# Finer scheduling of the feed-forward weight quantisation on VectorE, with the matching ScalarE cast slots

A Trainium2 kernel in raw Bass, reviewed for correctness before it was run.

## The reference

~~~python
import numpy as np
import jax
import jax.numpy as jnp
def _softmax(x, axis=-1):
    return jax.nn.softmax(x, axis=axis)
def _gelu(x):
    return jax.nn.gelu(x, approximate=True)
def _silu(x):
    return jax.nn.silu(x)
def _sigmoid(x):
    return jax.nn.sigmoid(x)
def _layernorm(x, axis=-1, eps=1e-05):
    m = jnp.mean(x, axis=axis, keepdims=True)
    v = jnp.var(x, axis=axis, keepdims=True)
    return (x - m) / jnp.sqrt(v + eps)
def _scatter_add(tgt, idx, src, axis=0):
    return tgt.at[idx].add(src)
def _segment_sum(src, seg, n):
    return jax.ops.segment_sum(src, seg, n)
kernel_name = 'mk_xattn_ffn_d1_seqx_r4_017173'
def setup_inputs(seed: int=0):
    np.random.seed(seed)
    _w = jnp.asarray
    def _rec_inputs():
        import jax
        import jax.numpy as jnp
        _rk = jax.random.key(seed)
        x = 7.22e-05 + 1 * jax.random.normal(jax.random.fold_in(_rk, 1), (16, 256, 256), jnp.float32)
        _lenS = 256 - jax.random.randint(jax.random.fold_in(_rk, 7), (16,), 0, max(1, 256 // 4) + 1, jnp.int32)
        _lenS2 = 256 - jax.random.randint(jax.random.fold_in(_rk, 8), (16,), 0, max(1, 256 // 4) + 1, jnp.int32)
        _ctx_1024P = jax.random.normal(jax.random.fold_in(_rk, 11), (16, 16, 256), jnp.float32)
        _ctx_1024c = jax.random.dirichlet(jax.random.fold_in(_rk, 511), 0.3 * jnp.ones((16,), jnp.float32), (16, 256))
        _ctx_1024t = jnp.einsum('bsk,bkd->bsd', _ctx_1024c, _ctx_1024P)
        _ctx_1024t = _ctx_1024t * jax.lax.rsqrt(jnp.mean(jnp.square(_ctx_1024t)) + 1e-12) * 0.953939
        ctx_1024 = 4.13588e-05 + 0.999923 * (_ctx_1024t + 0.3 * jax.random.normal(jax.random.fold_in(_rk, 611), (16, 256, 256), jnp.float32))
        return (x, ctx_1024)
    x, ctx_1024 = _rec_inputs()
    def _L0_xattn_setup():
        import jax, jax.numpy as jnp
        import numpy as np
        from jax import lax
        NUM_HEADS = 16
        DIM = 256
        BATCH = 4
        SEQ = 512
        key = jax.random.key(seed)
        ks = jax.random.split(key, 12)
        f32 = jnp.float32
        q = jax.random.normal(ks[0], (BATCH, SEQ, DIM), dtype=f32)
        k = jax.random.normal(ks[1], (BATCH, SEQ, DIM), dtype=f32)
        v = jax.random.normal(ks[2], (BATCH, SEQ, DIM), dtype=f32)
        lim = 1.0 / np.sqrt(DIM)
        Wi = jax.random.uniform(ks[3], (DIM, DIM), minval=-lim, maxval=lim, dtype=f32)
        bi = jax.random.uniform(ks[4], (DIM,), minval=-lim, maxval=lim, dtype=f32)
        Wg = jax.random.uniform(ks[5], (DIM, DIM), minval=-lim, maxval=lim, dtype=f32)
        bg = jax.random.uniform(ks[6], (DIM,), minval=-lim, maxval=lim, dtype=f32)
        Wo = jax.random.uniform(ks[7], (DIM, DIM), minval=-lim, maxval=lim, dtype=f32)
        bo = jax.random.uniform(ks[8], (DIM,), minval=-lim, maxval=lim, dtype=f32)
        A = jax.random.normal(ks[9], (DIM, DIM), dtype=f32) * 0.1
        Bm = jax.random.normal(ks[10], (DIM, DIM), dtype=f32) * 0.1
        decay = jnp.full((1, NUM_HEADS, 1), 0.9, dtype=f32)
        return dict(q=q, k=k, v=v, Wi=Wi, bi=bi, Wg=Wg, bg=bg, A=A, Bm=Bm, Wo=Wo, bo=bo, decay=decay)
    _L0_xattn_all = _L0_xattn_setup()
    _L0_xattn_in = {k: v for k, v in _L0_xattn_all.items() if k in ('Wi', 'bi', 'Wg', 'bg', 'A', 'Bm', 'Wo', 'bo', 'decay')}
    del _L0_xattn_all
    def _L0_ffn_setup():
        import jax, jax.numpy as jnp
        import numpy as np
        HIDDEN = 256
        INNER = 1024
        def _weight_quant(w):
            scale = 1.0 / jnp.clip(jnp.mean(jnp.abs(w)), 1e-05)
            wq = jnp.clip(jnp.round(w * scale), -1.0, 1.0) / scale
            return w + jax.lax.stop_gradient(wq - w)
        def _act_quant(x):
            scale = 127.0 / jnp.clip(jnp.max(jnp.abs(x), axis=-1, keepdims=True), 1e-05)
            xq = jnp.clip(jnp.round(x * scale), -128.0, 127.0) / scale
            return x + jax.lax.stop_gradient(xq - x)
        def _bitlinear(x, w):
            return jnp.einsum('bsi,oi->bso', _act_quant(x), _weight_quant(w))
        key = jax.random.key(seed)
        k0, k1, k2, k3 = jax.random.split(key, 4)
        x = jax.random.normal(k0, (4, 512, HIDDEN), dtype=jnp.float32)
        w_gate = jax.random.normal(k1, (INNER, HIDDEN), dtype=jnp.float32) / np.sqrt(HIDDEN)
        w_up = jax.random.normal(k2, (INNER, HIDDEN), dtype=jnp.float32) / np.sqrt(HIDDEN)
        w_down = jax.random.normal(k3, (HIDDEN, INNER), dtype=jnp.float32) / np.sqrt(INNER)
        return {'x': x, 'w_gate': w_gate, 'w_up': w_up, 'w_down': w_down}
    _L0_ffn_all = _L0_ffn_setup()
    _L0_ffn_in = {k: v for k, v in _L0_ffn_all.items() if k in ('w_gate', 'w_up', 'w_down')}
    del _L0_ffn_all
    return {'x': x, 'ctx_1024': ctx_1024, 'L0_xattn_Wi': _L0_xattn_in['Wi'], 'L0_xattn_bi': _L0_xattn_in['bi'], 'L0_xattn_Wg': _L0_xattn_in['Wg'], 'L0_xattn_bg': _L0_xattn_in['bg'], 'L0_xattn_A': _L0_xattn_in['A'], 'L0_xattn_Bm': _L0_xattn_in['Bm'], 'L0_xattn_Wo': _L0_xattn_in['Wo'], 'L0_xattn_bo': _L0_xattn_in['bo'], 'L0_xattn_decay': _L0_xattn_in['decay'], 'L0_ffn_w_gate': _L0_ffn_in['w_gate'], 'L0_ffn_w_up': _L0_ffn_in['w_up'], 'L0_ffn_w_down': _L0_ffn_in['w_down']}
def reference(x, ctx_1024, L0_xattn_Wi, L0_xattn_bi, L0_xattn_Wg, L0_xattn_bg, L0_xattn_A, L0_xattn_Bm, L0_xattn_Wo, L0_xattn_bo, L0_xattn_decay, L0_ffn_w_gate, L0_ffn_w_up, L0_ffn_w_down):
    import jax
    import jax.numpy as jnp
    def _L0_xattn_ref(q, k, v, Wi, bi, Wg, bg, A, Bm, Wo, bo, decay):
        import jax, jax.numpy as jnp
        import numpy as np
        from jax import lax
        NUM_HEADS = 16
        DIM = 256
        BATCH = 4
        SEQ = 512
        B, S, D = q.shape
        H = decay.shape[1]
        hd = D // H
        qh = jnp.moveaxis(q.reshape(B, S, H, hd), 1, 0)
        kh = jnp.moveaxis(k.reshape(B, S, H, hd), 1, 0)
        vh = jnp.moveaxis(v.reshape(B, S, H, hd), 1, 0)
        def step(carry, xs):
            r, state = carry
            qt, kt, vt = xs
            r = decay * r + kt * vt
            retained = (qt * r).reshape(B, D)
            inp = retained @ Wi.T + bi
            gate = jax.nn.sigmoid(inp @ Wg.T + bg)
            blended = gate * state + (1.0 - gate) * inp
            state = jnp.tanh(blended @ A.T + inp @ Bm.T)
            out = state @ Wo.T + bo
            return ((r, state), out)
        r0 = jnp.zeros((B, H, hd), dtype=q.dtype)
        s0 = jnp.zeros((B, D), dtype=q.dtype)
        _, outs = lax.scan(step, (r0, s0), (qh, kh, vh))
        return jnp.moveaxis(outs, 0, 1)
    def _L0_ffn_ref(x, w_gate, w_up, w_down):
        import jax, jax.numpy as jnp
        import numpy as np
        HIDDEN = 256
        INNER = 1024
        def _weight_quant(w):
            scale = 1.0 / jnp.clip(jnp.mean(jnp.abs(w)), 1e-05)
            wq = jnp.clip(jnp.round(w * scale), -1.0, 1.0) / scale
            return w + jax.lax.stop_gradient(wq - w)
        def _act_quant(x):
            scale = 127.0 / jnp.clip(jnp.max(jnp.abs(x), axis=-1, keepdims=True), 1e-05)
            xq = jnp.clip(jnp.round(x * scale), -128.0, 127.0) / scale
            return x + jax.lax.stop_gradient(xq - x)
        def _bitlinear(x, w):
            return jnp.einsum('bsi,oi->bso', _act_quant(x), _weight_quant(w))
        gate = jax.nn.silu(_bitlinear(x, w_gate))
        up = _bitlinear(x, w_up)
        return _bitlinear(gate * up, w_down)
    x = x + _L0_xattn_ref(_layernorm(x, axis=-1), ctx_1024, ctx_1024, L0_xattn_Wi, L0_xattn_bi, L0_xattn_Wg, L0_xattn_bg, L0_xattn_A, L0_xattn_Bm, L0_xattn_Wo, L0_xattn_bo, L0_xattn_decay)
    x = x + _L0_ffn_ref(_layernorm(x, axis=-1), L0_ffn_w_gate, L0_ffn_w_up, L0_ffn_w_down)
    return x
_drawn_inputs = setup_inputs
def setup_inputs(seed=0):
    import zlib
    import numpy as np
    out = dict(_drawn_inputs(seed))
    spreads = {'L0_xattn_decay': (0.8999999761581421, 0.2)}
    factors = {'L0_xattn_bi': 25.561, 'L0_xattn_bg': 38.838}
    for name, (base, spread) in spreads.items():
        noise = np.random.default_rng([zlib.crc32(name.encode()), seed]).standard_normal(out[name].shape)
        drawn = base * np.exp(spread * noise) if base else spread * noise
        out[name] = jnp.asarray(drawn.astype(out[name].dtype))
    for name, factor in factors.items():
        out[name] = (out[name] * factor).astype(out[name].dtype)
    return out
~~~

## The kernel before

This version passed the check below.

Parts that the change does not touch are left out, as marked.

~~~python
from contextlib import ExitStack
import concourse.bass as bass
from concourse import mybir
F32 = mybir.dt.float32
BF16 = mybir.dt.bfloat16
F16 = mybir.dt.float16
ALU = mybir.AluOpType
ACT = mybir.ActivationFunctionType
AX = mybir.AxisListType
P = 128
BATCH, SEQ, DIM, INNER = 16, 256, 256, 1024
STEPS = P // BATCH
TILES = SEQ // STEPS
KB = DIM // P
JB = INNER // P
HALF = INNER // 2
QUARTER = INNER // 4
LAST = STEPS - 1
LN_EPS = 1e-5
CLIP = 1e-5
QMAX = 127.0
KEPT_UNIT = 4096.0
A_PARTS = 3
SILU_PARTS = ((0,), (1,), (2, 3))
MAX_PARTS = ((0,), (1,), (2, 3))
MAGIC = 12582912.0
F16_MAGIC = 1536.0
F16_BITS = 0x6600
MAGIC_16 = MAGIC + F16_BITS
DOWN_BLOCKS = ((), (), (0,), (), (1, 2, 3, 4, 5, 6, 7))
KEPT_ON_VECTOR = 3
UNROLLED = 4
SUM_AT = ((-1, 4), (-1, 6), (0, 0), (0, 2), (0, 5), (0, 6))
TOTAL_AT = ((0, 0), (0, 3), (0, 7))
QUANTISE_AT = ((0, 2), (0, 3), (0, 6), (0, 7), (1, 1), (1, 3))
CAST_AT = ((0, 4), (0, 7), (1, 0), (1, 2), (1, 4), (1, 7))
FIRST_PHASE, FIRST_STEADY, FIRST_DRAINING, END_PHASE = -3, 5, TILES - 3, TILES + 3
def gated_recurrence_ffn(nc, x, ctx_t, wi, bi, wg, bg, a, bm, wo, bo, decay, w_gate, w_up, w_down, out):
    with ExitStack() as stack:
        def sb(name, shape, dt=F32):
            return stack.enter_context(nc.sbuf_tensor(name, shape, dt))
        def pair(name, shape, dt=F32):
            return [sb(f"{name}{n}", shape, dt) for n in range(2)]
        def bank(name, dt=F32):
            return stack.enter_context(nc.psum_tensor(name, [P, 2048 // (4 if dt == F32 else 2)], dt))
        def sem(name):
            return stack.enter_context(nc.semaphore(name))
        def sems(name, n):
            return [sem(f"{name}{k}") for k in range(n)]
        wi_sb, wg_sb, a_sb, bm_sb, wo_sb = (sb(n, [P, KB, DIM]) for n in ("wi_sb", "wg_sb", "a_sb", "bm_sb", "wo_sb"))
        bi_sb, bg_sb, decay_sb = (sb(n, [P, KB]) for n in ("bi_sb", "bg_sb", "decay_sb"))
        bo_sb = sb("bo_sb", [P, DIM])
        a_part = [sb(f"a_part{n}", [P, KB, DIM], BF16) for n in range(A_PARTS)]
        a_rest = [sb(f"a_rest{n}", [P, KB, DIM]) for n in range(A_PARTS)]
        w_f32 = [sb(f"w_f32_{m}", [P, 2 * INNER]) for m in range(3)]
        w_q = [sb(f"w_q_{m}", [P, 2 * INNER], BF16) for m in range(3)]
        wgate_q, wup_q = (w_q[m][:, :].rearrange("p (k n) -> p k n", k=KB) for m in range(2))
        wdown_q = w_q[2][:, :].rearrange("p (j n) -> p j n", j=JB)
        abs_junk = sb("abs_junk", [P, INNER])
        w_abs_sum = sb("w_abs_sum", [P, 2 * 3])
        w_total, w_mean, w_scale = (sb(n, [P, 3]) for n in ("w_total", "w_mean", "w_scale"))
        ident = sb("ident", [P, P])
        ident_f16 = sb("ident_f16", [P, P], F16)
        minus_half, eps = sb("minus_half", [P, 1]), sb("eps", [P, 1])
        ones = sb("ones", [P, DIM])
        decay_mask = sb("decay_mask", [P, KB, BATCH, STEPS + 1])
        x_in = pair("x_in", [P, DIM])
        ctx_in = pair("ctx_in", [P, KB, BATCH, STEPS])
        scan_in = sb("scan_in", [P, KB, BATCH, STEPS + 1])
        r_run = sb("r_run", [P, KB, BATCH, STEPS + 1])
        stats1, mv1, var1, rstd1 = sb("stats1", [P, 6]), sb("mv1", [P, 2]), sb("var1", [P, 1]), sb("rstd1", [P, 1])
        xn = sb("xn", [P, DIM])
        ret = sb("ret", [P, KB, STEPS, BATCH])
        inp = sb("inp", [P, KB, P])
        gate = sb("gate", [P, KB, STEPS, BATCH])
        scaled_gate = pair("scaled_gate", [P, KB, STEPS, BATCH])
        cand = sb("cand", [P, KB, P])
        kept = sb("kept", [P, KB, BATCH])
        kept_hi, kept_lo = sb("kept_hi", [P, KB, BATCH], F16), sb("kept_lo", [P, KB, BATCH], F16)
        state = pair("state", [P, KB, STEPS, BATCH])
        x_res = pair("x_res", [P, DIM])
        x2 = pair("x2", [P, DIM])
        stats_seen = sb("stats_seen", [P, 1])
        stats2, mv2, var2, rstd2 = sb("stats2", [P, 6]), sb("mv2", [P, 2]), sb("var2", [P, 1]), sb("rstd2", [P, 1])
        y = sb("y", [P, DIM])
        y_max, y_step, y_scale = sb("y_max", [P, 1]), sb("y_step", [P, 1]), sb("y_scale", [P, 1])
        y_round = sb("y_round", [P, DIM])
        yq_t = sb("yq_t", [P, KB, P], BF16)
        gu_step = pair("gu_step", [P, 2])
        sig = sb("sig", [P, INNER])
        h = sb("h", [P, INNER])
        h_max = sb("h_max", [P, len(MAX_PARTS)])
        h_top, h_clip, h_inv, h_scale = (sb(n, [P, 1]) for n in ("h_top", "h_clip", "h_inv", "h_scale"))
        d_step = pair("d_step", [P, 1])
        h_round = sb("h_round", [P, INNER])
        hq_t = sb("hq_t", [P, JB, P], BF16)
        x_out = pair("x_out", [P, DIM])
        z_bank = [bank(f"z_bank{n}") for n in range(2)]
        front, down_bank = bank("front"), bank("down_bank")
        g_bank, u_bank = [bank(f"g_bank{n}") for n in range(2)], [bank(f"u_bank{n}") for n in range(2)]
        z = [zb[:, 0:DIM].rearrange("p (k t b) -> p k t b", k=KB, b=BATCH) for zb in z_bank]
        xn_t = front[:, 0:DIM].rearrange("p (k t b) -> p k t b", k=KB, b=BATCH)
        inp_ps = front[:, DIM:2 * DIM].rearrange("p (k n) -> p k n", k=KB)
        gate_ps = front[:, 0:DIM].rearrange("p (k n) -> p k n", k=KB)
        h_t = front[:, :].bitcast(F16).rearrange("p (j n) -> p j n", j=JB)
        wo_ps = [zb[:, DIM:2 * DIM] for zb in z_bank]
        y_t = g_bank[0][:, :].bitcast(F16)[:, 0:DIM].rearrange("p (k n) -> p k n", k=KB)
        down_ps = down_bank[:, 0:DIM]
        def w_half(matrices, m, half):
            return matrices[m][:, half * INNER:(half + 1) * INNER]
        def low_half(rounded):
            return rounded[:, :].bitcast(F16).rearrange("p (n two) -> p n two", two=2)[:, :, 0]
        attn_w = sems("attn_w", 5)
        decay_loaded, small_w = sem("decay_loaded"), sem("small_w")
        ffn_w = sems("ffn_w", 3)
        x_loaded, ctx_loaded, res_loaded, stored = (sems(n, 2) for n in ("x_loaded", "ctx_loaded", "res_loaded", "stored"))
        pool_const, ident_zero, ident_done, mask_zero, mask_done, state_zero = (
            sem(n) for n in ("pool_const", "ident_zero", "ident_done", "mask_zero", "mask_done", "state_zero"))
        a_scaled, a_part_done, a_rest_done = sem("a_scaled"), sem("a_part_done"), sem("a_rest_done")
        w_summed, w_totalled, w_joined, w_meaned, w_scaled, w_rounded, w_clamped, w_ready = (
            sem(n) for n in ("w_summed", "w_totalled", "w_joined", "w_meaned", "w_scaled", "w_rounded", "w_clamped", "w_ready"))
        squared, carried, scanned = sem("squared"), sem("carried"), sem("scanned")
        stats1_done, mv1_done, var1_done, rstd1_done, xn_done = (
# ... lines 124 to 141 left out
        def active(tile):
            base, off = tile
            return not isinstance(base, int) or 0 <= base + off < TILES
        def after(eng, semaphore, tile, back_by=0):
            base, off = tile
            count = base + (off + 1 - back_by)
            if isinstance(count, int):
                count = min(count, TILES)
            if not isinstance(count, int) or count > 0:
                eng.wait_ge(semaphore, count)
        def after_dma(eng, pair_of_sems, tile, back_by=0):
            base, off = tile
            off -= back_by
            count = base * 8 + ((off - off % 2) * 8 + 16)
            if not isinstance(count, int) or count > 0:
                eng.wait_ge(pair_of_sems[off % 2], count)
        def phases(eng, phase):
# ... lines 159 to 172 left out
        def kept_parts(eng, ops, tile, s):
            ops.tensor_tensor(kept[:, :, :], state_before(eng, tile, s), scaled_gate[tile[1] % 2][:, :, s, :],
                              ALU.mult).then_inc(kept_done[s], 1)
            after(eng, kept_done[s], tile)
            after(eng, hi_done[s], tile)
# ... lines 178 to 180 left out
        def _(sp):
# ... lines 182 to 189 left out
            def phase(base, off):
                early, now, stored_tile = (base, off + 3), (base, off), (base, off - 3)
                if active(early):
                    load_front(early)
                if isinstance(base, int) and off == FIRST_PHASE:
                    sp.dma_start(decay_sb[:, :], decay).then_inc(decay_loaded, 16)
                if isinstance(base, int) and off == FIRST_PHASE + 2:
                    for m, src in enumerate((w_gate, w_up, w_down)):
                        sp.dma_start(w_f32[m][:, :], src).then_inc(ffn_w[m], 16)
                if isinstance(base, int) and off == FIRST_PHASE + 1:
                    sp.dma_start(bi_sb[:, :], bi).then_inc(small_w, 16)
                    sp.dma_start(bg_sb[:, :], bg).then_inc(small_w, 16)
                    sp.dma_start(bo_sb[:, :], bo.to_broadcast([P, DIM])).then_inc(small_w, 16)
                if active(now):
                    after(sp, x2_done, now, 2)
# ... lines 205 to 213 left out
        def _(pool):
# ... lines 215 to 224 left out
            def reciprocal_root(rstd, var, mv, mv_ready, var_ready, rstd_ready, norm_read, tile):
                after(pool, mv_ready, tile)
                after(pool, norm_read, tile, 1)
                nc.gpsimd.tensor_tensor(var[:, :], mv[:, 1:2], eps[:, :], ALU.add).then_inc(var_ready, 1)
                after(pool, var_ready, tile)
                nc.gpsimd.tensor_tensor(rstd[:, :], var[:, :], minus_half[:, :], ALU.pow).then_inc(rstd_ready, 1)
            def phase(base, off):
                b = off % 2
                norm_tile, now, back_tile, h_tile = (base, off + 3), (base, off), (base, off - 1), (base, off - 2)
                for s in range(STEPS):
# ... lines 235 to 240 left out
                    if s == 4 and active(h_tile):
                        after(pool, x2_done, h_tile)
                        after_dma(pool, stored, h_tile, 2)
                        nc.gpsimd.tensor_tensor(x_out[b][:, :], x2[b][:, :], ones[:, :], ALU.mult).then_inc(x2_copied, 1)
                    if s == 6 and active(norm_tile):
                        reciprocal_root(rstd1, var1, mv1, mv1_done, var1_done, rstd1_done, xn_done, norm_tile)
                    if s == 7 and active(now):
                        after_dma(pool, res_loaded, now)
                        if isinstance(base, int) and off == 0:
                            pool.wait_ge(small_w, 48)
                        nc.gpsimd.tensor_tensor(x_res[b][:, :], x_res[b][:, :], bo_sb[:, :],
                                                ALU.add).then_inc(bo_added, 1)
            phases(pool, phase)
        @block.scalar
        def _(act):
            for n, (dst, src) in enumerate(((wi_sb, wi), (wg_sb, wg), (bm_sb, bm), (a_sb, a), (wo_sb, wo))):
                act.dma_start(dst[:, :, :].rearrange("p k n -> p (k n)"), src).then_inc(attn_w[n], 16)
            def sum_weights(piece):
                m, half = piece // 2, piece % 2
                act.wait_ge(ffn_w[m], 16)
                if piece:
                    act.wait_ge(w_summed, piece)
                nc.scalar.activation(abs_junk[:, :], w_half(w_f32, m, half), ACT.Abs,
                                     accum_out=w_abs_sum[:, piece:piece + 1]).then_inc(w_summed, 1)
            def cast_weights(piece):
                act.wait_ge(w_clamped, piece + 1)
                nc.scalar.activation(w_half(w_q, piece // 2, piece % 2), w_half(w_f32, piece // 2, piece % 2), ACT.Copy,
                                     bias=-MAGIC).then_inc(w_ready, 1)
            def sigmoid(tile, n, step):
                after(act, g_done[n], tile)
# ... lines 271 to 274 left out
            def phase(base, off):
                b = off % 2
                norm_tile, front_tile, now = (base, off + 3), (base, off + 1), (base, off)
                back_tile, h_tile = (base, off - 1), (base, off - 2)
                static = isinstance(base, int)
                for s in range(STEPS):
                    if active(now):
                        if s == 0:
                            after(act, wo_done, now, 2)
                        after(act, z_done[s], now)
                        nc.scalar.activation(state[b][:, :, s, :], z[b][:, :, s, :],
                                             ACT.Tanh).then_inc(state_done[s], 1)
                    if static and (off, s) in SUM_AT:
                        sum_weights(SUM_AT.index((off, s)))
                    if static and (off, s) in CAST_AT:
                        cast_weights(CAST_AT.index((off, s)))
                    if s == 0 and active(h_tile):
                        sigmoid(h_tile, 1, gu_step[b])
                    if s == 1 and active(front_tile):
                        if isinstance(base, int) and off == -1:
                            act.wait_ge(small_w, 48)
                        after(act, wi_done, front_tile)
                        after(act, cand_done, front_tile, 1)
                        after(act, bm_done, front_tile, 1)
                        nc.scalar.activation(inp[:, 0, :], inp_ps[:, 0, :], ACT.Identity, bias=bi_sb[:, 0:1])
                        nc.scalar.activation(inp[:, 1, :], inp_ps[:, 1, :], ACT.Identity,
                                             bias=bi_sb[:, 1:2]).then_inc(inp_done, 1)
                    if s == 2 and active(norm_tile):
                        after_dma(act, ctx_loaded, norm_tile)
                        after(act, scanned, norm_tile, 1)
                        nc.scalar.activation(scan_in[:, :, :, 1:STEPS + 1], ctx_in[1 - b][:, :, :, :],
                                             ACT.Square).then_inc(squared, 1)
                    if s == 3 and active(front_tile):
                        after(act, wg_done, front_tile)
                        after(act, cand_done, front_tile, 1)
                        after(act, scaled_gate_done, front_tile, 1)
                        g = gate[:, :, :, :].rearrange("p k t b -> p k (t b)")
                        nc.scalar.activation(g[:, 0, :], gate_ps[:, 0, :], ACT.Sigmoid, bias=bg_sb[:, 0:1])
                        nc.scalar.activation(g[:, 1, :], gate_ps[:, 1, :], ACT.Sigmoid,
                                             bias=bg_sb[:, 1:2]).then_inc(gate_done, 1)
                    if s == 4 and active(h_tile):
                        after(act, h_scale_done, h_tile)
                        after(act, h_t_done, h_tile, 1)
                        nc.scalar.activation(h_round[:, :], h[:, :], ACT.Copy, bias=MAGIC_16,
                                             scale=h_scale[:, 0:1]).then_inc(h_round_done, 1)
                    if s == 5 and active(back_tile):
                        after(act, y_t_done, back_tile)
                        after(act, u_done[1], back_tile, 1)
                        nc.scalar.activation(yq_t[:, :, :], y_t, ACT.Copy, bias=-F16_MAGIC).then_inc(yq_t_done, 1)
                    if s == 5 and active(front_tile):
                        after(act, gate_done, front_tile)
                        after(act, kept_done[LAST], front_tile, 2)
                        nc.scalar.activation(scaled_gate[1 - b][:, :, :, :], gate[:, :, :, :], ACT.Copy,
                                             scale=KEPT_UNIT).then_inc(scaled_gate_done, 1)
                    if s == 6 and active(back_tile):
                        sigmoid(back_tile, 0, gu_step[1 - b])
                    if s == 7 and active(h_tile):
                        after(act, h_t_done, h_tile)
                        after(act, down_done, h_tile, 1)
                        nc.scalar.activation(hq_t[:, :, :], h_t, ACT.Copy, bias=-F16_MAGIC).then_inc(hq_t_done, 1)
            act.wait_ge(pool_const, 1)
            nc.scalar.activation(abs_junk[:, 0:1], ones[:, 0:1], ACT.Sigmoid)
            phases(act, phase)
        @block.vector
        def _(dve):
            def set_up():
                nc.vector.memset(decay_mask[:, :, :, :], 0.0).then_inc(mask_zero, 1)
                nc.vector.memset(state[1][:, :, LAST, :], 0.0).then_inc(state_zero, 1)
                nc.vector.memset(r_run[:, :, :, STEPS:STEPS + 1], 0.0).then_inc(state_zero, 1)
                dve.wait_ge(mask_zero, 1)
                dve.wait_ge(decay_loaded, 16)
                dve.wait_ge(pool_const, 1)
                for k in range(KB):
                    nc.vector.tensor_scalar(decay_mask[:, k, :, 1:STEPS + 1],
                                            ones[:, 0:P].rearrange("p (b t) -> p b t", b=BATCH),
                                            decay_sb[:, k:k + 1], None, ALU.mult).then_inc(mask_done, 1)
                dve.wait_ge(mask_done, KB)
                dve.wait_ge(state_zero, 2)
            def split_a():
                dve.wait_ge(attn_w[3], 16)
                nc.vector.tensor_scalar(a_rest[0][:, :, :], a_sb[:, :, :], 1.0 / KEPT_UNIT, None,
                                        ALU.mult).then_inc(a_scaled, 1)
                dve.wait_ge(a_scaled, 1)
                for n in range(A_PARTS):
                    if n:
                        dve.wait_ge(a_part_done, n)
                        nc.vector.tensor_tensor(a_rest[n][:, :, :], a_rest[n - 1][:, :, :], a_part[n - 1][:, :, :],
                                                ALU.subtract).then_inc(a_rest_done, 1)
                        dve.wait_ge(a_rest_done, n)
                    nc.vector.tensor_copy(a_part[n][:, :, :], a_rest[n][:, :, :]).then_inc(a_part_done, 1)
            def scale_weights(m):
                dve.wait_ge(w_totalled, m + 1)
                nc.vector.tensor_reduce(w_total[:, m:m + 1], down_bank[:, 2 * m:2 * m + 2], AX.X,
                                        ALU.add).then_inc(w_joined, 1)
                dve.wait_ge(w_joined, m + 1)
                nc.vector.tensor_scalar(w_mean[:, m:m + 1], w_total[:, m:m + 1], 1.0 / (DIM * INNER), CLIP, ALU.mult,
                                        ALU.max).then_inc(w_meaned, 1)
                dve.wait_ge(w_meaned, m + 1)
                nc.vector.reciprocal(w_scale[:, m:m + 1], w_mean[:, m:m + 1]).then_inc(w_scaled, 1)
                dve.wait_ge(w_scaled, m + 1)
            def quantise_weights(piece):
                m, w = piece // 2, w_half(w_f32, piece // 2, piece % 2)
                nc.vector.tensor_scalar(w, w, w_scale[:, m:m + 1], MAGIC, ALU.mult, ALU.add).then_inc(w_rounded, 1)
                dve.wait_ge(w_rounded, piece + 1)
                nc.vector.tensor_scalar(w, w, MAGIC - 1.0, MAGIC + 1.0, ALU.max, ALU.min).then_inc(w_clamped, 1)
            def recur(tile, s):
                if s == 0:
                    after(dve, scaled_gate_done, tile)
                nc.vector.tensor_tensor(kept_hi[:, :, :], state_before(dve, tile, s),
                                        scaled_gate[tile[1] % 2][:, :, s, :], ALU.mult).then_inc(hi_done[s], 1)
                if s == KEPT_ON_VECTOR:
                    kept_parts(dve, nc.vector, tile, s)
            def silu_part(tile, n, step):
                at, to = SILU_PARTS[n][0] * QUARTER, (SILU_PARTS[n][-1] + 1) * QUARTER
                half = at // HALF
                after(dve, sig_done[half], tile)
                if n == 0:
                    after(dve, h_round_done, tile, 1)
                nc.vector.scalar_tensor_tensor(h[:, at:to], g_bank[half][:, at - half * HALF:to - half * HALF],
                                               step[:, 0:1], sig[:, at:to], ALU.mult, ALU.mult).then_inc(silu_done[n], 1)
            def up_quarter(tile, q):
                n, at = q // 2, q % 2 * QUARTER
                after(dve, u_done[n], tile)
                after(dve, silu_done[min(q, len(SILU_PARTS) - 1)], tile)
                part = h[:, q * QUARTER:(q + 1) * QUARTER]
                nc.vector.tensor_tensor(part, part, u_bank[n][:, at:at + QUARTER], ALU.mult).then_inc(up_done[q], 1)
            def max_part(tile, n):
                for q in MAX_PARTS[n]:
                    after(dve, up_done[q], tile)
                after(dve, h_top_done, tile, 1)
                at, to = MAX_PARTS[n][0] * QUARTER, (MAX_PARTS[n][-1] + 1) * QUARTER
                nc.vector.tensor_reduce(h_max[:, n:n + 1], h[:, at:to], AX.X, ALU.max,
                                        apply_absolute_value=True).then_inc(h_max_done[n], 1)
            def phase(base, off):
                b = off % 2
                now, front_tile, next_tile, norm_tile = (base, off), (base, off + 1), (base, off + 2), (base, off + 3)
                back_tile, h_tile, last_tile = (base, off - 1), (base, off - 2), (base, off - 3)
                for s in range(STEPS):
                    if active(now):
                        recur(now, s)
                    if isinstance(base, int) and (off, s) in QUANTISE_AT:
                        piece = QUANTISE_AT.index((off, s))
                        if piece % 2 == 0:
                            scale_weights(piece // 2)
                        quantise_weights(piece)
                    if s == 0 and active(h_tile):
                        up_quarter(h_tile, 0)
                        silu_part(h_tile, 1, gu_step[b])
                        max_part(h_tile, 0)
                        up_quarter(h_tile, 1)
                    if s == 1 and active(h_tile):
                        max_part(h_tile, 1)
                        silu_part(h_tile, 2, gu_step[b])
                        up_quarter(h_tile, 2)
                    if s == 2:
                        if active(h_tile):
                            up_quarter(h_tile, 3)
                        if active(back_tile):
                            after(dve, wo_done, back_tile)
                            after(dve, bo_added, back_tile)
                            after(dve, x2_copied, back_tile, 2)
                            nc.vector.tensor_tensor(x2[1 - b][:, :], wo_ps[1 - b], x_res[1 - b][:, :],
                                                    ALU.add).then_inc(x2_done, 1)
                        if active(back_tile):
                            after(dve, x2_done, back_tile)
                            nc.vector.bn_stats(stats2[:, :], x2[1 - b][:, :]).then_inc(stats2_done, 1)
                        if active(back_tile):
                            after(dve, stats2_done, back_tile)
                            nc.vector.tensor_copy(stats_seen[:, :], stats2[:, 0:1])
                            nc.vector.bn_aggr(mv2[:, :], stats2[:, :]).then_inc(mv2_done, 1)
                    if s == 3:
                        if active(h_tile):
                            max_part(h_tile, 2)
                        if active(back_tile):
                            after(dve, rstd2_done, back_tile)
                            nc.vector.tensor_scalar(y[:, :], x2[1 - b][:, :], mv2[:, 0:1], rstd2[:, :], ALU.subtract,
                                                    ALU.mult).then_inc(y_done, 1)
                    if s == 4:
                        if active(h_tile):
                            for n in range(len(MAX_PARTS)):
                                after(dve, h_max_done[n], h_tile)
                            nc.vector.tensor_reduce(h_top[:, :], h_max[:, :], AX.X, ALU.max).then_inc(h_top_done, 1)
                        if active(back_tile):
                            after(dve, y_done, back_tile)
                            nc.vector.tensor_reduce(y_max[:, :], y[:, :], AX.X, ALU.max,
                                                    apply_absolute_value=True).then_inc(y_max_done, 1)
                        if active(h_tile):
                            after(dve, h_top_done, h_tile)
                            nc.vector.tensor_scalar(h_clip[:, :], h_top[:, :], gu_step[b][:, 1:2], CLIP, ALU.mult, ALU.max).then_inc(h_clip_done, 1)
                        if active(back_tile):
                            after(dve, y_max_done, back_tile)
                            nc.vector.tensor_scalar(y_step[:, :], y_max[:, :], CLIP, 1.0 / QMAX, ALU.max,
                                                    ALU.mult).then_inc(y_step_done, 1)
                        if active(h_tile):
                            after(dve, h_clip_done, h_tile)
                            nc.vector.reciprocal(h_inv[:, :], h_clip[:, :]).then_inc(h_inv_done, 1)
                        if active(back_tile):
                            after(dve, y_step_done, back_tile)
                            nc.vector.reciprocal(y_scale[:, :], y_step[:, :]).then_inc(y_scale_done, 1)
                        if active(h_tile):
                            after(dve, h_inv_done, h_tile)
                            after(dve, h_round_done, h_tile, 1)
                            nc.vector.tensor_scalar(h_scale[:, :], h_inv[:, :], QMAX, gu_step[b][:, 1:2], ALU.mult,
                                                    ALU.mult).then_inc(h_scale_done, 1)
                        if active(back_tile):
                            after(dve, y_scale_done, back_tile)
                            after(dve, y_t_done, back_tile, 1)
                            nc.vector.tensor_scalar(y_round[:, :], y[:, :], y_scale[:, :], MAGIC_16, ALU.mult,
                                                    ALU.add).then_inc(y_round_done, 1)
                    if s == 5 and active(front_tile):
                        after(dve, gate_done, front_tile)
                        after(dve, inp_done, front_tile)
                        after(dve, ac_done, front_tile, 1)
                        nc.vector.scalar_tensor_tensor(
                            cand[:, :, :].rearrange("p k n -> p (k n)"),
                            gate[:, :, :, :].rearrange("p k t b -> p (k t b)"), 1.0,
                            inp[:, :, :].rearrange("p k n -> p (k n)"), ALU.subtract, ALU.mult,
                            reverse0=True).then_inc(cand_done, 1)
                    if s == 5 and active(norm_tile):
                        after_dma(dve, x_loaded, norm_tile)
                        nc.vector.bn_stats(stats1[:, :], x_in[1 - b][:, :]).then_inc(stats1_done, 1)
                    if s == 5 and active(back_tile):
                        nc.vector.tensor_scalar(gu_step[1 - b][:, :], w_mean[:, 0:2], y_step[:, :], None,
                                                ALU.mult).then_inc(gu_step_done, 1)
                    if s == 5 and active(h_tile):
                        nc.vector.tensor_scalar(d_step[b][:, :], h_clip[:, :], 1.0 / QMAX, w_mean[:, 2:3], ALU.mult,
                                                ALU.mult).then_inc(d_step_done, 1)
                    if s == 5 and active(norm_tile):
                        after(dve, scanned, norm_tile, 1)
                        after(dve, xn_done, norm_tile, 1)
# ... lines 505 to 507 left out
                    if s == 5 and active(next_tile):
# ... lines 509 to 511 left out
                        nc.vector.tensor_tensor(ret[:, :, :, :], xn_t,
                                                r_run[:, :, :, 1:STEPS + 1].rearrange("p k b t -> p k t b"),
                                                ALU.mult).then_inc(ret_done, 1)
                    if s == 6 and active(last_tile):
                        after(dve, down_done, last_tile)
                        after(dve, d_step_done, last_tile)
                        after(dve, x2_copied, last_tile)
                        nc.vector.scalar_tensor_tensor(x_out[1 - b][:, :], down_ps, d_step[1 - b][:, :],
                                                       x_out[1 - b][:, :], ALU.mult, ALU.add).then_inc(out_done, 1)
                    if s == 6 and active(norm_tile):
                        after(dve, squared, norm_tile)
                        after(dve, carried, norm_tile)
                        after(dve, ret_done, norm_tile, 1)
                        nc.vector.tensor_tensor_scan(
                            r_run[:, :, :, :].rearrange("p k b t -> p (k b t)"),
                            decay_mask[:, :, :, :].rearrange("p k b t -> p (k b t)"),
                            scan_in[:, :, :, :].rearrange("p k b t -> p (k b t)"), 0.0, ALU.mult,
                            ALU.add).then_inc(scanned, 1)
                    if s == 7 and active(norm_tile):
                        after(dve, rstd1_done, norm_tile)
                        after(dve, xn_t_done, norm_tile, 1)
                        nc.vector.tensor_scalar(xn[:, :], x_in[1 - b][:, :], mv1[:, 0:1], rstd1[:, :], ALU.subtract,
                                                ALU.mult).then_inc(xn_done, 1)
                    if s == 7 and active(back_tile):
                        silu_part(back_tile, 0, gu_step[1 - b])
                if isinstance(base, int) and off == -2:
                    split_a()
            set_up()
            phases(dve, phase)
        @block.tensor
        def _(pe):
# ... lines 543 to 576 left out
            def phase(base, off):
                b = off % 2
                static = isinstance(base, int)
                now, front_tile, next_tile = (base, off), (base, off + 1), (base, off + 2)
                back_tile, h_tile, last_tile = (base, off - 1), (base, off - 2), (base, off - 3)
                for s in range(STEPS):
# ... lines 583 to 595 left out
                    if static and (off, s) in TOTAL_AT:
                        m = TOTAL_AT.index((off, s))
                        pe.wait_ge(w_summed, 2 * m + 2)
                        if m:
                            pe.wait_ge(w_joined, m)
                        nc.tensor.matmul(down_bank[:, 2 * m:2 * m + 2], ones[:, 0:P], w_abs_sum[:, 2 * m:2 * m + 2],
                                         start=True, stop=True).then_inc(w_totalled, 1)
                    if s == 0 and active(h_tile):
                        after(pe, up_done[3], h_tile, 1)
# ... lines 605 to 672 left out
_INS = ["x", "ctx_t", "wi", "bi", "wg", "bg", "a", "bm", "wo", "bo", "decay", "w_gate", "w_up", "w_down"]
def kernel(x, ctx_1024, L0_xattn_Wi, L0_xattn_bi, L0_xattn_Wg, L0_xattn_bg, L0_xattn_A, L0_xattn_Bm, L0_xattn_Wo,
# ... lines 675 to 686 left out
    arrays = {
        "x": x.reshape(BATCH, TILES, STEPS, DIM).transpose(1, 2, 0, 3).reshape(TILES, P, DIM),
        "ctx_t": ctx.reshape(BATCH, TILES, STEPS, KB, P).transpose(1, 4, 3, 0, 2).reshape(TILES, P, DIM),
        "wi": transposed(L0_xattn_Wi), "bi": by_feature(L0_xattn_bi),
        "wg": transposed(L0_xattn_Wg), "bg": by_feature(L0_xattn_bg),
        "a": transposed(L0_xattn_A), "bm": transposed(L0_xattn_Bm),
        "wo": transposed(L0_xattn_Wo), "bo": np.asarray(L0_xattn_bo).reshape(1, DIM),
        "decay": by_feature(np.repeat(heads, DIM // heads.size)),
        "w_gate": transposed(L0_ffn_w_gate), "w_up": transposed(L0_ffn_w_up), "w_down": transposed(L0_ffn_w_down),
    }
    arrays = {name: np.ascontiguousarray(v) for name, v in arrays.items()}
    nc = bacc.Bacc("TRN2", target_bir_lowering=False, num_devices=1)
    args = [nc.dram_tensor(n, arrays[n].shape, _mybir.dt.from_np(arrays[n].dtype), kind="ExternalInput").ap()
            for n in _INS]
    args.append(nc.dram_tensor("out", (TILES, P, DIM), _mybir.dt.float32, kind="ExternalOutput").ap())
    gated_recurrence_ffn(nc, *args)
    got = run_bass_kernel_spmd(nc, [arrays], core_ids=[0]).results[0]["out"]
    return got.reshape(TILES, STEPS, BATCH, DIM).transpose(2, 0, 1, 3).reshape(BATCH, SEQ, DIM)
~~~

## The change

The one-off quantisation of the three feed-forward matrices used to run on VectorE in a few long bursts inside the first recurrence steps. The change cuts it into four kinds of step (mean, inverse, round, clamp) and places each in a named `(phase, step)` slot through `WEIGHTS_AT`. The same-engine waits between dependent steps should then mostly be met by the time they are reached, and the recurrence should be held up less. The final ScalarE cast moves to `(2, 2)` to follow the later final clamp.

~~~diff
--- before.py
+++ after.py
@@ -31,10 +31,15 @@
 KEPT_ON_VECTOR = 3
 UNROLLED = 4
 SUM_AT = ((-1, 4), (-1, 6), (0, 0), (0, 2), (0, 5), (0, 6))
 TOTAL_AT = ((0, 0), (0, 3), (0, 7))
-QUANTISE_AT = ((0, 2), (0, 3), (0, 6), (0, 7), (1, 1), (1, 3))
-CAST_AT = ((0, 4), (0, 7), (1, 0), (1, 2), (1, 4), (1, 7))
+CAST_AT = ((0, 4), (0, 7), (1, 0), (1, 2), (1, 4), (2, 2))
+WEIGHTS_AT = {
+    (0, 1): (("mean", 0),), (0, 2): (("inverse", 0), ("round", 0)), (0, 3): (("clamp", 0), ("round", 1)),
+    (0, 4): (("clamp", 1), ("mean", 1)), (0, 5): (("inverse", 1),), (0, 6): (("round", 2), ("clamp", 2)),
+    (0, 7): (("round", 3),), (1, 0): (("clamp", 3), ("mean", 2)), (1, 1): (("inverse", 2), ("round", 4)),
+    (1, 3): (("clamp", 4),), (1, 6): (("round", 5),), (1, 7): (("clamp", 5),),
+}
 FIRST_PHASE, FIRST_STEADY, FIRST_DRAINING, END_PHASE = -3, 5, TILES - 3, TILES + 3
 def gated_recurrence_ffn(nc, x, ctx_t, wi, bi, wg, bg, a, bm, wo, bo, decay, w_gate, w_up, w_down, out):
     with ExitStack() as stack:
         def sb(name, shape, dt=F32):
@@ -361,23 +366,26 @@
                         nc.vector.tensor_tensor(a_rest[n][:, :, :], a_rest[n - 1][:, :, :], a_part[n - 1][:, :, :],
                                                 ALU.subtract).then_inc(a_rest_done, 1)
                         dve.wait_ge(a_rest_done, n)
                     nc.vector.tensor_copy(a_part[n][:, :, :], a_rest[n][:, :, :]).then_inc(a_part_done, 1)
-            def scale_weights(m):
-                dve.wait_ge(w_totalled, m + 1)
-                nc.vector.tensor_reduce(w_total[:, m:m + 1], down_bank[:, 2 * m:2 * m + 2], AX.X,
-                                        ALU.add).then_inc(w_joined, 1)
-                dve.wait_ge(w_joined, m + 1)
-                nc.vector.tensor_scalar(w_mean[:, m:m + 1], w_total[:, m:m + 1], 1.0 / (DIM * INNER), CLIP, ALU.mult,
-                                        ALU.max).then_inc(w_meaned, 1)
-                dve.wait_ge(w_meaned, m + 1)
-                nc.vector.reciprocal(w_scale[:, m:m + 1], w_mean[:, m:m + 1]).then_inc(w_scaled, 1)
-                dve.wait_ge(w_scaled, m + 1)
-            def quantise_weights(piece):
-                m, w = piece // 2, w_half(w_f32, piece // 2, piece % 2)
-                nc.vector.tensor_scalar(w, w, w_scale[:, m:m + 1], MAGIC, ALU.mult, ALU.add).then_inc(w_rounded, 1)
-                dve.wait_ge(w_rounded, piece + 1)
-                nc.vector.tensor_scalar(w, w, MAGIC - 1.0, MAGIC + 1.0, ALU.max, ALU.min).then_inc(w_clamped, 1)
+            def prepare_weights(what, n):
+                m, w = n // 2, w_half(w_f32, n // 2, n % 2) if what in ("round", "clamp") else None
+                if what == "mean":
+                    dve.wait_ge(w_totalled, n + 1)
+                    nc.vector.tensor_reduce(w_total[:, n:n + 1], down_bank[:, 2 * n:2 * n + 2], AX.X,
+                                            ALU.add).then_inc(w_joined, 1)
+                    dve.wait_ge(w_joined, n + 1)
+                    nc.vector.tensor_scalar(w_mean[:, n:n + 1], w_total[:, n:n + 1], 1.0 / (DIM * INNER), CLIP, ALU.mult,
+                                            ALU.max).then_inc(w_meaned, 1)
+                if what == "inverse":
+                    dve.wait_ge(w_meaned, n + 1)
+                    nc.vector.reciprocal(w_scale[:, n:n + 1], w_mean[:, n:n + 1]).then_inc(w_scaled, 1)
+                if what == "round":
+                    dve.wait_ge(w_scaled, m + 1)
+                    nc.vector.tensor_scalar(w, w, w_scale[:, m:m + 1], MAGIC, ALU.mult, ALU.add).then_inc(w_rounded, 1)
+                if what == "clamp":
+                    dve.wait_ge(w_rounded, n + 1)
+                    nc.vector.tensor_scalar(w, w, MAGIC - 1.0, MAGIC + 1.0, ALU.max, ALU.min).then_inc(w_clamped, 1)
             def recur(tile, s):
                 if s == 0:
                     after(dve, scaled_gate_done, tile)
                 nc.vector.tensor_tensor(kept_hi[:, :, :], state_before(dve, tile, s),
@@ -411,13 +419,11 @@
                 back_tile, h_tile, last_tile = (base, off - 1), (base, off - 2), (base, off - 3)
                 for s in range(STEPS):
                     if active(now):
                         recur(now, s)
-                    if isinstance(base, int) and (off, s) in QUANTISE_AT:
-                        piece = QUANTISE_AT.index((off, s))
-                        if piece % 2 == 0:
-                            scale_weights(piece // 2)
-                        quantise_weights(piece)
+                    if isinstance(base, int):
+                        for what, n in WEIGHTS_AT.get((off, s), ()):
+                            prepare_weights(what, n)
                     if s == 0 and active(h_tile):
                         up_quarter(h_tile, 0)
                         silu_part(h_tile, 1, gu_step[b])
                         max_part(h_tile, 0)
~~~

## The check

The check is the build for the chip, then a run in the instruction-level simulator with its race detector on. The run must end, and the outputs must be finite and agree with the reference within bounds. The ways it can end:

A. it passes
B. a data race: two accesses to the same memory (SBUF, PSUM or DRAM) that nothing orders, a PSUM bank conflict among them
C. a semaphore race: a wait that different increments can meet, or an increment or clear that is not ordered with a wait and can change what the wait sees
D. deadlock or hang: instructions wait on each other for ever, whether the build finds the cycle, the simulator stops, or the run times out
E. NaN or inf turns up in an output or on the way
F. wrong values: finite, but they differ from the reference by more than the check allows
G. a read of memory that was never written or still holds another tile's data, or an access out of bounds
H. the build refuses the kernel: no space, an operand or instruction that the hardware rules do not allow, or a check of the builder such as low-precision accumulation
I. the chip stops the program with an error

## The review, before the run

The arithmetic and operands are unchanged. What changes is order and distance, so the risks are deadlock, miscounted semaphores and lost ordering.

**Semaphore counts on VectorE, in program order.**
- `w_joined` and `w_meaned`: the means run at (0,1), (0,4), (1,0). The inverses at (0,2), (0,5), (1,1) wait for `w_meaned` 1, 2, 3. Each wait comes before the next mean is issued, so no later increment can meet it.
- `w_scaled`: rounds 0 and 1 wait for 1, rounds 2 and 3 for 2, rounds 4 and 5 for 3. The inverses precede them at (0,2), (0,5), (1,1).
- `w_rounded`: rounds run at (0,2), (0,3), (0,6), (0,7), (1,1), (1,6). Clamps run at (0,3), (0,4), (0,6), (1,0), (1,3), (1,7), waiting for 1 to 6. In (0,3) the clamp of piece 0 is listed before the round of piece 1. Clamp n always precedes round n+1, so the count is exact.
- `w_clamped` rises in piece order 0 to 5, as `act.wait_ge(w_clamped, piece + 1)` assumes.

**Casts against clamps.** Casts at (0,4), (0,7), (1,0), (1,2), (1,4), (2,2) follow clamps at (0,3), (0,4), (0,6), (1,0), (1,3), (1,7). Every clamp lies in an earlier slot than its cast. Phase 2 is below `FIRST_STEADY = 5`, so the `static` test still emits the last cast.

**Deadlock through PE.**
- Mean 0 at (0,1) needs the total PE issues at (0,0), which needs the ScalarE sums at (-1,4) and (-1,6).
- Mean 1 at (0,4) needs the total at (0,3). That needs sums up to (0,2) and `w_joined >= 1` from (0,1).
- Mean 2 at (1,0) needs the total at (0,7). That needs sums up to (0,6) and `w_joined >= 2` from (0,4). Before (0,6), ScalarE waits for clamp 0, from (0,3).
- No visible link leads forward in VectorE's order. `recur` ahead of each mean already needs the previous step's tanh, so PE has passed that step's recurrence matmuls.

**`down_bank`.** PE writes totals and VectorE reads them. `dve.wait_ge(w_totalled, n + 1)` orders each read after its write, and `pe.wait_ge(w_joined, m)` orders the next write after the read. The first down product belongs to phase 3, behind `hq_t`, whose chain passes through VectorE work after mean 2. There is no bank conflict.

**`w_f32` in place.** The Abs sums finish before the total, hence before the mean and the round. The clamp waits for the round and the cast waits for the clamp. Other pieces are disjoint halves.

**`w_mean` readers.** The old code waited for the mean inside one burst; this one waits in "inverse". `gu_step` first reads columns 0 and 1 at (1,5), after the wait for 2 at (0,5). `d_step` first reads column 2 at (2,5), after the wait for 3 at (1,1). Both same-engine reads stay ordered. That wait matters: the Trainium skill's VectorE page says same-engine order alone does not make a read after a write safe.

**`w_scale`.** The column is written by the inverse, and every round waits on `w_scaled`.

**Least trusted place.** The PE waits on `w_ready` are in lines not shown. The last cast moved from (1,7) to (2,2), behind the ScalarE sigmoid at (2,0), which needs `g_done[1]`. If PE waited for all six casts before that gate product or an early up product, ScalarE and PE would lock.

The sixth piece is only `w_down`, first used in phase 3. The old schedule already forbade a wait for six before `g_done[0]`, because the sigmoid at (1,6) preceded the old cast. Gate needs two casts and up needs four, done by (0,7) and (1,2). Even with no explicit wait for six, `hq_t_done` at (2,7) follows the cast in ScalarE order.

**Numerics and shapes.** Same instructions, constants and slices. The one-element tuples in `WEIGHTS_AT` carry their commas, and all six rounds, six clamps, three means and three inverses appear once.

Chances: A 92%, B 2%, C 1%, D 3%, E 0.3%, F 1%, G 0.4%, H 0.2%, I 0.1%.

Forecast: A

## The result

The version passed the check.

## Why

The version before the change passed the same check, and the new one keeps every instruction's operands and constants. Only VectorE's order and distances change, plus the slot of one ScalarE cast. What had to hold is the ordering.

**Same-engine reads after writes.** Each of the four kinds of step opens with a wait. Inverse waits on `w_meaned`, round on `w_scaled`, clamp on `w_rounded`. The producer always stands in an earlier slot, or earlier in the same slot's tuple. Round 2 and clamp 2 share (0,6) and are listed in that order. Rounds run in piece order, and clamp n precedes round n+1 throughout, so `dve.wait_ge(w_rounded, n + 1)` needs exactly the rounds already issued.

**The moved wait on the mean.** The mean step now ends with no wait on its own `tensor_scalar`. The wait stands in the inverse: `dve.wait_ge(w_meaned, n + 1)`. Two later readers take no wait of their own on `w_meaned`. `gu_step` reads `w_mean[:, 0:2]` first at (1,5), after the inverse of matrix 1 at (0,5). `d_step` reads `w_mean[:, 2:3]` first at (2,5), after the inverse of matrix 2 at (1,1). An inverse placed after its reader would have left that read without this wait, and whether other waits on VectorE would still order it is not shown (not run).

**The loop through PE.** Mean 1 at (0,4) needs the total at (0,3). That total waits for `pe.wait_ge(w_summed, 2 * m + 2)`, four sums, the last at (0,2) on ScalarE, and for `w_joined` of 1 from mean 0 at (0,1). All of these lie in earlier slots. Mean 2 at (1,0) likewise follows the total at (0,7), the sums up to (0,6) and mean 1.

Suppose mean 1 had been put in (0,1). On VectorE it would precede `recur` of step 2. On ScalarE, sum 3 at (0,2) comes after the tanh of step 2, which needs that `recur` by way of PE. VectorE would wait for the total, the total for the sum, and the sum for VectorE (not run).

**`down_bank`.** PE writes the totals into one bank and VectorE reads them from it. `pe.wait_ge(w_joined, m)` holds the next total until the previous reduction is done. `dve.wait_ge(w_totalled, n + 1)` holds each reduction until its total is written. The down products come behind `hq_t` of tile 0 at (2,7), which rests on `h_scale` at (2,4), long after mean 2.

**In-place weights.** All sums of a matrix finish before its total, so no Abs read of `w_f32` meets a round's write. Casts wait with `act.wait_ge(w_clamped, piece + 1)`, and all six clamps lie in earlier slots than their casts. The last pair is (1,7) and (2,2).

**The last cast.** In ScalarE's order, (2,2) stands behind the sigmoid at (2,0), the `inp` activations at (2,1) and the tanh of step 2. PE must therefore not wait for the sixth cast before producing what those need. The PE lines that wait on `w_ready` are left out, so this could not be read off. The run ended, which settles that no such circular wait exists.

The evidence does not settle where PE takes the sixth `w_ready`, or whether the finer slots save time, since no timing is shown.

## On a chip

The Trainium skill's VectorE page says that a same-engine read after a write can be stale on trn2 without a semaphore; the code places a wait before each such read in the changed steps. No chip run is shown, so behaviour and speed there stay open.

## The review in hindsight

The forecast was right. What decided it was setting the slots of `WEIGHTS_AT`, `CAST_AT`, `SUM_AT` and `TOTAL_AT` side by side. That showed that every producer in those tables precedes its consumer in them, and that the wait moved into the inverse still covers the later readers of `w_mean`.

The least trusted place was well chosen: the only cast that moved, judged against PE waits that are left out. There the review's list was a little short. It says the cast stands "behind the ScalarE sigmoid at (2,0), which needs `g_done[1]`". The `inp` activations at (2,1) and the tanh of steps 0 to 2 in phase 2 also come first, and they too depend on PE. The closing argument, that `w_down` is not used before `hq_t` at (2,7), covers them too only if PE does not wait for the sixth cast ahead of that use. That stands in the lines left out, and the run settled it.

## What to carry to other kernels

When a burst of dependent steps is spread over schedule slots, list the new slot of every producer and consumer per engine, and check that no wait needs something issued later on the waiting engine, also by way of another engine. When a wait moves from one step into the next, look for other readers of the value that relied on the old place. The Trainium skill's VectorE page gives the reason: program order on that engine does not make a read after a write safe.
